# A change to a kernel

A Trainium2 kernel in Tile. Each change is traced through the code before it is run; then its result is given, and at the end why.

## The inputs

From the reference program:

~~~python
kernel_name = 'mk_decoder_preln_d4_seqx_r8_7e2dc1'
~~~

The reference program's inputs, by name, type and shape:

~~~text
x: float32 [4, 256, 128]
ctx_1024: float32 [4, 256, 128]
itok_BxS_0_511: int32 [4, 256]
L0_attn_W_Q: float32 [8, 128, 16]
L0_attn_W_K: float32 [8, 128, 16]
L0_attn_W_V: float32 [8, 128, 16]
L0_attn_W_G: float32 [128, 128]
L0_attn_W_O: float32 [128, 128]
L0_attn_gn_weight: float32 [128]
L0_attn_gn_bias: float32 [128]
L0_xattn_w_q: float32 [128, 128]
L0_xattn_w_kv: float32 [128, 16]
L0_xattn_w_concat: float32 [128, 128]
L0_ffn_router_w: float32 [16, 128]
L0_ffn_gate_up_proj: float32 [16, 128, 256]
L0_ffn_down_proj: float32 [16, 128, 128]
L0_ffn_shared_gate_w: float32 [512, 128]
L0_ffn_shared_up_w: float32 [512, 128]
L0_ffn_shared_down_w: float32 [128, 512]
L1_attn_q: float32 [128]
L1_attn_k: float32 [128]
L1_attn_log_decay: float32 [16]
L1_attn_norm_weight: float32 [128]
L1_attn_o_w: float32 [128, 128]
L1_xattn_w_kv_comp: float32 [128, 32]
L1_xattn_w_q_down: float32 [128, 48]
L1_xattn_w_q_up: float32 [48, 1024]
L1_xattn_w_q_rope: float32 [48, 1024]
L1_xattn_w_k_up: float32 [32, 1024]
L1_xattn_w_k_rope: float32 [32, 64]
L1_xattn_w_v_up: float32 [32, 1024]
L1_xattn_w_out: float32 [1024, 128]
L1_ffn_router_indices: int32 [256, 2]
L1_ffn_routing_weights: float32 [256, 8]
L1_ffn_gate_up_proj: float32 [8, 128, 256]
L1_ffn_gate_up_proj_bias: float32 [8, 256]
L1_ffn_down_proj: float32 [8, 128, 128]
L1_ffn_down_proj_bias: float32 [8, 128]
L2_attn_Wq: float32 [128, 128]
L2_attn_bq: float32 [128]
L2_attn_Wk: float32 [128, 128]
L2_attn_bk: float32 [128]
L2_attn_Wv: float32 [128, 128]
L2_attn_bv: float32 [128]
L2_attn_Wo: float32 [128, 128]
L2_attn_bo: float32 [128]
L2_xattn_Wq: float32 [128, 128]
L2_xattn_bq: float32 [128]
L2_xattn_Wk: float32 [128, 128]
L2_xattn_bk: float32 [128]
L2_xattn_Wv: float32 [128, 128]
L2_xattn_bv: float32 [128]
L2_xattn_Wo: float32 [128, 128]
L2_xattn_bo: float32 [128]
L2_ffn_ln1_w: float32 [128]
L2_ffn_ln1_b: float32 [128]
L2_ffn_w1: float32 [512, 128]
L2_ffn_b1: float32 [512]
L2_ffn_ln2_w: float32 [512]
L2_ffn_ln2_b: float32 [512]
L2_ffn_w2: float32 [128, 512]
L2_ffn_b2: float32 [128]
L3_attn_Wq: float32 [128, 1024]
L3_attn_bq: float32 [1024]
L3_attn_Wk: float32 [128, 1024]
L3_attn_bk: float32 [1024]
L3_attn_Wv: float32 [128, 1024]
L3_attn_bv: float32 [1024]
L3_attn_Wo: float32 [1024, 128]
L3_attn_bo: float32 [128]
L3_xattn_Wq: float32 [128, 128]
L3_xattn_bq: float32 [128]
L3_xattn_Wk: float32 [128, 128]
L3_xattn_bk: float32 [128]
L3_xattn_Wv: float32 [128, 128]
L3_xattn_bv: float32 [128]
L3_xattn_ln_g: float32 [128]
L3_xattn_ln_b: float32 [128]
L3_xattn_Wo: float32 [128, 128]
L3_xattn_bo: float32 [128]
L3_ffn_shared_up: float32 [512, 128]
L3_ffn_shared_gate: float32 [512, 128]
L3_ffn_shared_down: float32 [128, 512]
L3_ffn_routed_up: float32 [7, 512, 128]
L3_ffn_routed_gate: float32 [7, 512, 128]
L3_ffn_routed_down: float32 [7, 128, 512]
L3_ffn_router_w: float32 [7, 128]
~~~

## The kernel

This version passes the check below. Parts that the changes do not touch are left out, as marked.

~~~python
import math
from contextlib import ExitStack
import numpy as np
import concourse.bass as bass
import concourse.tile as tile
from concourse import mybir
from concourse._compat import with_exitstack
from concourse.masks import make_causal_mask, make_identity
F32 = mybir.dt.float32
F32R = mybir.dt.float32r
BF16 = mybir.dt.bfloat16
I32 = mybir.dt.int32
U32 = mybir.dt.uint32
AF = mybir.ActivationFunctionType
ALU = mybir.AluOpType
AX = mybir.AxisListType
P = 128
# ... lines 18 to 25 stand in the diff
    def add(self, name, a):
        a = np.asarray(a, np.float32)
        n = int(np.prod(a.shape[1:]))
        self.at[name] = (self.cols, a.shape)
        self.parts.append((self.cols, n, a))
        self.cols += n
    def array(self):
        out = np.zeros((P, self.cols), np.float32)
        for c, n, a in self.parts:
            out[: a.shape[0], c : c + n] = a.reshape(a.shape[0], n)
        return out
    def view(self, t, name):
        c, shape = self.at[name]
        v = t[: shape[0], c : c + int(np.prod(shape[1:]))]
        if len(shape) == 3:
            v = v.rearrange("p (a b) -> p a b", a=shape[1])
        elif len(shape) == 4:
            v = v.rearrange("p (a b c) -> p a b c", a=shape[1], b=shape[2])
        return v
def slots(w, heads, slot):
    w = np.asarray(w)
    w = w.reshape(w.shape[0], heads, -1)
    out = np.zeros((w.shape[0], heads, slot), w.dtype)
    out[:, :, : w.shape[2]] = w
    return out.reshape(w.shape[0], heads * slot)
def fourfold(w, heads):
    w = np.asarray(w)
    w = w.reshape(w.shape[0], heads, 1, 8)
    return np.broadcast_to(w, (w.shape[0], heads, 4, 8)).reshape(w.shape[0], heads * 32)
LOW_Q = np.tile(np.repeat([0.0, 1.0, 0.0, 1.0], 8), 4).reshape(P, 1).astype(np.float32)
LOW_K = np.tile(np.repeat([0.0, 0.0, 1.0, 1.0], 8), 4).reshape(P, 1).astype(np.float32)
def by_group(w):
    return np.ascontiguousarray(w.reshape(-1, P, w.shape[1]).transpose(1, 0, 2))
# ... lines 59 to 62 left out
def swap_pairs(w):
    return w.reshape(*w.shape[:-1], -1, 2)[..., ::-1].reshape(w.shape)
def xpos_tables():
    dh, half = 16, 8
    pos = np.arange(S, dtype=np.float64)
# ... lines 68 to 72 left out
    for sc in (scale, 1.0 / scale):
# ... lines 74 to 76 left out
        out.append(t.reshape(P, 2, S).astype(np.float32))
# ... lines 78 to 100 left out
def pack(a):
    s = {}
    q = s["L0A"] = Slab()
    for n in "QK":
        w = a[f"L0_attn_W_{n}"].transpose(1, 0, 2)
        q.add(n, slots(w, 8, 32).reshape(P, 2, P))
        q.add(n + "s", slots(swap_pairs(w), 8, 32).reshape(P, 2, P))
# ... lines 108 to 114 stand in the diff
    q.add("tQ", tq)
    q.add("tK", tk)
    decay = decay_table()
# ... lines 118 to 120 left out
    q = s["L0X"] = Slab()
# ... lines 122 to 126 left out
    q = s["C8"] = Slab()
# ... lines 128 to 137 left out
    al = np.zeros((4, 32, 4, S))
    slope = alibi_slopes().reshape(4, 4) * math.sqrt(8.0)
    for g in range(4):
        al[:, 2 * g : 2 * g + 2, g] = 1.0
        al[:, 8:10, g] = -slope[g][:, None, None] * np.arange(S)
    q = s["C8a"] = Slab()
    q.add("al", al.reshape(P, 4, S))
    m = s["M"] = Slab()
    m.add("iota", rows(np.arange(16)))
    m.add("r0", a["L0_ffn_router_w"].T)
    m.add("r3", a["L3_ffn_router_w"].T)
# ... lines 149 to 154 stand in the diff
        q.add("g", gu[4 * i : 4 * i + 4, :, :P].transpose(1, 0, 2))
        q.add("u", gu[4 * i : 4 * i + 4, :, P:].transpose(1, 0, 2))
        q.add("d", dn[4 * i : 4 * i + 4].transpose(1, 0, 2))
    def shared(name, g, u, d):
# ... lines 159 to 162 left out
    shared("L0F4", a["L0_ffn_shared_gate_w"], a["L0_ffn_shared_up_w"], a["L0_ffn_shared_down_w"])
    q = s["L1A"] = Slab()
# ... lines 165 to 170 left out
    q = s["L1K"] = Slab()
# ... lines 172 to 176 left out
    q = s["L1X"] = Slab()
# ... lines 178 to 183 left out
    q = s["L1Xa"] = Slab()
    q.add("qu", paired(a["L1_xattn_w_q_up"], 48))
    q.add("ku", paired(a["L1_xattn_w_k_up"], 32))
    q = s["L1Xb"] = Slab()
# ... lines 188 to 200 left out
    for n in ("attn", "xattn"):
        q = s["L2A" if n == "attn" else "L2X"] = Slab()
# ... lines 203 to 211 left out
    q = s["L2F"] = Slab()
    for n in ("b1", "ln2_w", "ln2_b"):
        q.add(n, rows(a["L2_ffn_" + n]))
    q = s["L2Fw"] = Slab()
# ... lines 216 to 219 left out
    for x in "qkv":
        q = s["L3A" + x] = Slab()
        q.add(x, a[f"L3_attn_W{x}"].reshape(P, 8, P))
    q = s["L3Ao"] = Slab()
    q.add("o", by_group(a["L3_attn_Wo"]))
    q = s["L3X"] = Slab()
    for x in "qkvo":
# ... lines 227 to 230 left out
    shared("L3F7", a["L3_ffn_shared_gate"], a["L3_ffn_shared_up"], a["L3_ffn_shared_down"])
    for e in range(7):
        shared(f"L3F{e}", a["L3_ffn_routed_gate"][e], a["L3_ffn_routed_up"][e], a["L3_ffn_routed_down"][e])
# ... lines 234 to 242 left out
def interleaved(*threads):
    live = [[0.0, i, g] for i, g in enumerate(threads)]
    while live:
# ... lines 246 to 251 left out
def tile_decoder(ctx: ExitStack, tc: tile.TileContext, slabs, dram, out):
    nc = tc.nc
    const = ctx.enter_context(tc.tile_pool(name="const", bufs=1))
    wts = ctx.enter_context(tc.tile_pool(name="wts", bufs=SLOTS))
    work = ctx.enter_context(tc.tile_pool(name="work", bufs=1))
    small = ctx.enter_context(tc.tile_pool(name="small", bufs=2))
    psum = ctx.enter_context(tc.tile_pool(name="psum", bufs=2, space=bass.MemoryType.PSUM))
# ... lines 259 to 265 left out
    class Weights:
        def __init__(self, name, tile, cuts=()):
            self.slab, self.t = slabs[name], tile
            n = self.slab.cols
            for c0, c1 in zip((0, *cuts), (*cuts, n)):
                nc.sync.dma_start(self.t[:, c0:c1], dram[name][:, c0:c1])
        def __getitem__(self, name):
            return self.slab.view(self.t, name)
# ... lines 274 to 297 stand in the diff
        t = const.tile([P, 4, P], F32, tag=f"x{hf}", name=f"x{hf}")
# ... lines 299 to 315 stand in the diff
    make_identity(nc, ident)
    ident16 = const.tile([P, P], BF16, tag="ident16", name="ident16")
    nc.vector.tensor_copy(ident16, ident)
    tri = const.tile([P, P], F32, tag="tri", name="tri")
    make_causal_mask(nc, tri, NEG)
    ones = const.tile([P, P], F32, tag="ones", name="ones")
    nc.gpsimd.memset(ones, 1.0)
    mhalf = const.tile([P, 1], F32, tag="mhalf", name="mhalf")
# ... lines 324 to 333 stand in the diff
            return work.tile(list(shape), dtype, tag=f"{tag}{hf}", bufs=2, name=f"{name}_{hf}")
        def gt(name, shape, dtype=F32):
            return work.tile(list(shape), dtype, tag=f"gt{hf}", bufs=2, name=f"{name}_{hf}")
        def one(tag, name, shape=(P, 4, P), bufs=1):
            return work.tile(list(shape), F32, tag=f"{tag}{hf}", bufs=bufs, name=f"{name}_{hf}")
        def sm(name, shape, dtype=F32):
            tag = f"sm{'x'.join(map(str, shape[1:]))}{dtype}_{hf}"
            return small.tile(list(shape), dtype, tag=tag, name=f"{name}_{hf}")
        def ps(name, shape=(P, 512), dtype=F32):
            return psum.tile(list(shape), dtype, tag="ps", name=f"{name}_{hf}")
        def sc_tile(name):
            return psum.tile([P, 2, 512], F32, tag="sc", name=f"{name}_{hf}")
        def av_tile(name, shape=(P, 512)):
            return psum.tile(list(shape), F32, tag=f"av{hf}", bufs=1, name=f"{name}_{hf}")
        def rsqrt(var, eps, scale=1.0):
            o = sm("ri", list(var.shape))
            nc.vector.tensor_scalar(o, var, scale, eps, ALU.mult, ALU.add)
            nc.gpsimd.tensor_tensor(o, o, mhalf.to_broadcast(list(var.shape)), ALU.pow)
# ... lines 352 to 369 left out
        def normalised(tiles=4):
# ... lines 371 to 373 left out
            yT = one("yT", "yT", (P, 512), 2)
            evac(yT[:, : tiles * P], pt)
            return yT
        def add_bias(bo):
            nc.gpsimd.tensor_tensor(x, x, bo.unsqueeze(1).to_broadcast([P, 4, P]), ALU.add)
        def add_batch(b, po):
            c = slice(2 * (b % 2), 2 * (b % 2) + 2)
            nc.vector.tensor_tensor(x[:, c, :], po, x[:, c, :], ALU.add)
        def batch(yT, b):
            return yT[:, (b % 2) * S : (b % 2 + 1) * S]
# ... lines 384 to 391 left out
        def retention():
            w, tb, dec = ring["L0A"], ring["L0T"], [ring["L0D0"], ring["L0D1"]]
            yT = normalised()
# ... lines 395 to 405 left out
            def project(b):
                qk = {}
                for n in "QK":
                    r = big("qt" if n == "Q" else "kt", f"r{n}{b}", [P, 2, S])
                    for g in range(2):
                        pq = ps(f"p{n}{b}_{g}", (P, 2, S))
                        nc.tensor.matmul(pq[:, 0, :], w[n][:, g, :], batch(yT, b), start=True, stop=True)
                        nc.tensor.matmul(pq[:, 1, :], w[n + "s"][:, g, :], batch(yT, b), start=True, stop=True)
                        m = t2(f"m{n}{b}_{g}", (P, 2, S))
# ... lines 415 to 418 left out
                for c in range(2):
                    nc.tensor.matmul(pv[:, c, :], batch(yT, b)[:, c * P : (c + 1) * P], w["V"], start=True, stop=True)
                v = big("v", f"rv{b}", [P, 2, P])
                evac(v, pv)
                return qk["Q"], qk["K"], v
            def scores(b, hp, f):
                q, k, _ = f
                sc = sc_tile(f"rs{b}_{hp}")
# ... lines 427 to 435 left out
                s = t4(f"rp{b}_{hp}", [P, 2, 3 * P])
# ... lines 437 to 441 left out
            def product(b, hp, f, s):
                v = f[2]
                if hp == 0:
                    ys[b] = av_tile(f"ry{b}", (P, 2, P))
                y = ys[b]
                for i in range(2):
                    h = slice((2 * hp + i) * 16, (2 * hp + i + 1) * 16)
                    nc.tensor.matmul(y[:, 0, h], s[:, i, 0:P], v[:, 0, h], start=True, stop=True)
                    nc.tensor.matmul(y[:, 1, h], s[:, i, P : 2 * P], v[:, 0, h], start=True, stop=False)
                    nc.tensor.matmul(y[:, 1, h], s[:, i, 2 * P : 3 * P], v[:, 1, h], start=False, stop=True)
                if hp == 3:
                    finish(b, y)
            def finish(b, y):
# ... lines 455 to 458 left out
                yc = t2(f"yc{b}", (P, 16, 16))
                nc.vector.tensor_tensor(yc, y3, mean.unsqueeze(2).to_broadcast([P, 16, 16]), ALU.subtract)
                sq = t2(f"sq{b}", (P, 16, 16))
# ... lines 462 to 465 left out
                yn = t2(f"yn{b}", (P, 2, P))
# ... lines 467 to 473 left out
                o = t2(f"ro{b}", (P, S))
                nc.vector.tensor_scalar(o, pt, gwb[:, 0:1], gwb[:, 1:2], ALU.mult, ALU.add)
# ... lines 476 to 482 stand in the diff
            yield 5
            waiting = None
            for b in batches:
                for hp in range(4):
                    s = scores(b, hp, f)
                    if waiting is not None:
                        product(*waiting)
                    waiting = (b, hp, f, s)
# ... lines 491 to 502 stand in the diff
            for n in ("lq", "lk", "lo", "sel", "one"):
                c8[n] = const.tile(
                    list(w[n].shape), F32R if n in ("sel", "one") else F32, tag=f"c8{n}", name=f"c8{n}"
                )
                nc.vector.tensor_copy(c8[n], w[n])
            ring.done("C8")
            c8["nm"] = []
            for i in range(2):
                m = const.tile([P, 2, P], F32R, tag=f"c8nm{i}", name=f"c8nm{i}")
                z = t2(f"c8z{i}", (P, 2, 4, 32))
# ... lines 513 to 515 left out
                c8["nm"].append(m)
        def halves(out, v, low, bias, low_bias):
            h = t2("half", v.shape, F32R)
            if bias is None:
                nc.scalar.activation(h, v, AF.Identity, scale=low)
                nc.vector.tensor_tensor(out, v, h.bitcast(F32), ALU.subtract)
            else:
                nc.scalar.activation(h, v, AF.Identity, scale=low, bias=low_bias)
# ... lines 524 to 540 stand in the diff
                g, r0 = u // 2, u % 2 * 2
                sc = sc_tile(f"{stage}sa{b}_{u}")
                if u == 0:
                    mx[b] = sm("mx8", [P, 2, 4, 4])
                for qc in range(2):
                    nk = (qc + 1) * P if causal else S
                    for i in range(2):
                        r = slice(32 * (r0 + i), 32 * (r0 + i) + 32)
                        o = sc[:, i, qc * S : qc * S + nk]
                        nc.tensor.matmul(
                            o, q(g)[r, qc * P : (qc + 1) * P], k(g)[r, :nk], start=True, stop=not causal
                        )
                        if causal:
                            nc.tensor.matmul(o, c8["one"][r, :], c8["al"][r, g, :nk], start=False, stop=True)
                if causal:
# ... lines 556 to 569 left out
                if u == 7:
                    m = c8["nm"][hf]
# ... lines 572 to 580 left out
                    pt = ps(f"{stage}nt{b}", (P, S))
                    for c in range(2):
                        nc.tensor.transpose(pt[:, c * P : (c + 1) * P], m[:, c, :].bitcast(F32), ident)
                    t = gt(f"{stage}nm{b}", [P, S], F32R)
                    nc.scalar.copy(t, pt)
                    nmT[b] = t
            def second(b, u):
                q, k = f[b]
                g, r0 = u // 2, u % 2 * 2
                sc = sc_tile(f"{stage}sb{b}_{u}")
                p = t4(f"{stage}p{b}_{u}", [P, 2, 2, S])
                for i in range(2):
                    r = slice(32 * (r0 + i), 32 * (r0 + i) + 32)
                    if causal:
                        for kc in range(2):
                            q0 = kc * P
                            o = sc[:, i, kc * S + q0 : kc * S + S]
                            nc.tensor.matmul(
                                o, c8["al"][r, g, kc * P : (kc + 1) * P], nmT[b][r, q0:], start=True, stop=False
# ... lines 600 to 632 left out
            def product(b, u, p):
                v = vs[b]
                g, r0 = u // 2, u % 2 * 2
                if u % 4 == 0:
                    avs[b] = av_tile(f"{stage}av{b}_{g}", (P, 2, S))
                if u == 0:
                    ots[b] = big("ot", f"{stage}o{b}", [P, 4, S])
                av = avs[b]
                for kc in range(2):
                    q0 = kc * P if causal else 0
                    for i in range(2):
                        r = 32 * (r0 + i)
                        nc.tensor.matmul(
                            av[r : r + 32, g % 2, q0:],
                            v(2 * u + i, kc),
                            p[:, i, kc, q0:],
                            start=(kc == 0),
                            stop=(kc == 1),
                        )
                if u % 4 == 3:
                    evac(ots[b][:, g - 1 : g + 1, :], av)
            def finish(b):
                ot = ots.pop(b)
                on = t2(f"{stage}on{b}", (P, 2, P))
                for c in range(2):
                    pt = ps(f"{stage}ot{b}_{c}", (P, 4, P))
                    for g in range(4):
                        nc.tensor.transpose(pt[:, g, :], ot[:, g, c * P : (c + 1) * P], ident)
# ... lines 661 to 669 left out
                pt = transposed(on, 2, f"{stage}oT{b}")
                o = t2(f"{stage}of{b}", (P, S))
                evac(o, pt)
                po = ps(f"{stage}po{b}", (P, 2, P))
                for c in range(2):
                    nc.tensor.matmul(po[:, c, :], o[:, c * P : (c + 1) * P], wo, start=True, stop=True)
                add_batch(b, po)
            f[batches[0]] = pre(batches[0])
# ... lines 678 to 680 left out
            for s in range(n + lead + 1):
                if s < n:
                    b, u = batches[s // 8], s % 8
                    first(b, u)
                    if s == 3:
                        yield 0.7
                        f[batches[1]] = pre(batches[1])
                        yield 2
                j = s - lead
                if 0 <= j < n:
                    b = batches[j // 8]
                    if j % 8 == 0:
                        vs[b] = values(b)
                    waiting.append((b, j % 8, second(b, j % 8)))
                if j >= 1:
                    done = waiting.pop(0)
                    product(*done)
                    if done[1] == 7:
                        yield 1
                        finish(done[0])
                yield 0.7 * (s < n) + 1.2 * (j >= 0)
        def cross0():
            w, c8 = ring["L0X"], shared["c8"]
            yT = normalised()
            yield 4
            def pre(b):
                qt = big("qt", f"xq{b}", [P, 4, S], F32R)
                per_group(
                    w["q"], batch(yT, b), 4, lambda g, pq: halves(qt[:, g : g + 2, :], pq, c8["lq"], None, None)
# ... lines 710 to 712 left out
                kt = big("kt", f"xk{b}", [P, S], F32R)
                halves(kt, pk, c8["lk"], None, None)
                return lambda g: qt[:, g, :], lambda g: kt
            def values(b):
                pv = ps(f"xpv{b}", (P, 2, 8))
                for c in range(2):
                    nc.tensor.matmul(pv[:, c, :], context(b)[:, c * P : (c + 1) * P], w["v"], start=True, stop=True)
# ... lines 720 to 731 stand in the diff
            def source(b):
                return context(b) if cross else batch(yT, b)
            def pre(b):
                qt = big("qt", f"{stage}q{b}", [P, 4, S], F32R)
                kt = big("kt", f"{stage}k{b}", [P, 4, S], F32R)
                def use(t, n):
                    def to(g, pq):
                        for j in range(2):
                            i = slice(g + j, g + j + 1)
                            halves(t[:, g + j, :], pq[:, j, :], c8["l" + n], w["b" + n][:, i], w["l" + n][:, i])
                    return to
                per_group(w["q"], batch(yT, b), 4, use(qt, "q"))
                per_group(w["k"], source(b), 4, use(kt, "k"))
                return lambda g: qt[:, g, :], lambda g: kt[:, g, :]
            def values(b):
                pv = ps(f"{stage}pv{b}", (P, 2, P))
                for c in range(2):
                    nc.tensor.matmul(pv[:, c, :], source(b)[:, c * P : (c + 1) * P], w["v"], start=True, stop=True)
                v = values8(f"{stage}v{b}", 16)
                for c in range(2):
                    nc.vector.tensor_tensor(
                        v[:, c, :, 0:8],
                        pv[:, c, :].rearrange("p (h d) -> p h d", d=8),
                        w["bv"].rearrange("p (h d) -> p h d", d=8),
# ... lines 756 to 774 stand in the diff
            pt = transposed(o.rearrange("p (t q) -> p t q", q=P), 4, "fT")
            nc.vector.tensor_tensor(x, pt.rearrange("p (t q) -> p t q", q=P), x, ALU.add)
# ... lines 777 to 783 stand in the diff
            pt = ps("cT")
            for t in range(4):
                nc.tensor.transpose(pt[:n, t * P : (t + 1) * P], cw[:, t, :], ident)
            cT = one("y", "cT", (P, 512))
            evac(cT[:n, :], pt[:n, :])
            return cT
        def experts0():
            yT = normalised()
            yield 4
            pl = ps("lg", (P, 4, 16))
            for t in range(4):
                nc.tensor.matmul(pl[:, t, :], yT[:, t * P : (t + 1) * P], wM["r0"], start=True, stop=True)
# ... lines 796 to 808 left out
            for t in range(4):
                nc.vector.tensor_scalar(
                    cw[:, t, :], wM["iota"], ixf[:, t : t + 1], sg[:, t : t + 1], ALU.is_equal, ALU.mult
# ... lines 812 to 836 stand in the diff
            e = sm("le", [P, 1])
            nc.vector.tensor_scalar(e, w["ld"], -1.0, 80.0, ALU.mult, ALU.min)
            nc.scalar.activation(e, e, AF.Exp)
# ... lines 840 to 845 left out
            nc.tensor.matmul(pq, w["same"], qk, start=True, stop=True)
            nc.vector.tensor_copy(cols[:, 0:1], pq)
            nc.vector.tensor_tensor(cols[:, 1:2], pq, w["nw"], ALU.mult)
            shared["lin"] = lam, cols
        def linear():
            w = ring["L1A"]
            if "lin" not in shared:
                linear_prepare(w)
            lam, cols = shared["lin"]
            yT = normalised()
            yield 4
            s = t2("ls", (P, 2, S))
            for b in range(2):
                nc.vector.tensor_tensor_scan(s[:, b, :], lam, yT[:, b * S : (b + 1) * S], 0.0, ALU.mult, ALU.add)
            s = s.rearrange("p b t -> p (b t)")
            sq = t2("lsq")
            nc.scalar.activation(sq, s, AF.Square, scale=cols[:, 0:1])
            o = t2("lo")
# ... lines 864 to 866 left out
            po = ps("lr", (P, 4, P))
# ... lines 868 to 870 left out
            for t in range(4):
                c = slice(t * P, (t + 1) * P)
                nc.tensor.matmul(po[:, t, :], o[:, c], w["o"], start=True, stop=True)
            rs = rsqrt(pm, 1e-6, 1.0 / D)
            for t in range(4):
                nc.vector.scalar_tensor_tensor(x[:, t, :], po[:, t, :], rs[:, t : t + 1], x[:, t, :], ALU.mult, ALU.add)
            ring.done("L1A")
            yield 4
        def latent_keys():
            w = ring["L1K"]
# ... lines 881 to 888 left out
            none = const.tile([P, 2, 8], F32, tag="lnone", name="lnone")
# ... lines 890 to 893 left out
            mask = const.tile([P, 8, 3], F32, tag="lmask", name="lmask")
            nc.vector.tensor_scalar(mask, ok, -NEG, NEG, ALU.mult, ALU.add)
            nc.vector.tensor_scalar(s, s, 0.0, 257.0, ALU.max, ALU.min)
            at = sm("lat", [P, 2, 8])
            for b in range(B):
                nc.vector.tensor_scalar(at[:, 0, 2 * b : 2 * b + 2], s[:, 2 * b : 2 * b + 2], 258.0 * b, None, ALU.add)
            nc.vector.tensor_tensor(at[:, 1], s, w["t"], ALU.subtract)
            ati = const.tile([P, 2, 8], I32, tag="lati", name="lati")
            nc.vector.tensor_copy(ati, at)
            uT = const.tile([P, 24, P], F32, tag="luT", name="luT")
            kv = const.tile([P, 8, 3, 32], F32, tag="lkv", name="lkv")
            def fetch(i):
                got = []
# ... lines 907 to 916 left out
            got = [fetch(0), fetch(1)]
# ... lines 918 to 926 left out
            for b in range(B):
                mb = t2(f"lmb{b}", (P, P))
                nc.vector.tensor_copy(mb, mean[:, b : b + 1].to_broadcast([P, P]))
                nc.tensor.matmul(pm[:, b, :], mb, w["kvc"], start=True, stop=True)
            mkv = const.tile([P, B, 32], F32, tag="lmkv", name="lmkv")
            evac(mkv, pm)
            yield 4
            for i in range(8):
                rows3, turns = got.pop(0)
                pt = transposed(rows3.rearrange("p (j f) -> p j f", j=3), 3, f"lrT{i}")
                rT = t2(f"lrTs{i}", (P, 3, P))
# ... lines 938 to 941 left out
                u = t2(f"lu{i}", (P, 3, P))
                cos, sin = (turns[:, 192 * k : 192 * k + 192].rearrange("p (j f) -> p j f", j=3) for k in range(2))
                m = t2(f"lm{i}", (P, 2, 3, 64))
# ... lines 945 to 953 left out
                if i + 2 < 8:
                    got.append(fetch(i + 2))
                yield 2
                pu = ps(f"luT{i}", (P, 3 * P))
# ... lines 958 to 961 left out
            shared["keys"] = mask, uT, kv
            ring.done("L1K")
        def latent_prepare(w, wa, wb):
# ... lines 965 to 974 left out
            wo = const.tile([P, 4, P], F32, tag="mwo", name="mwo")
            for g in range(4):
                for pr in range(2):
                    po = ps(f"mo{g}_{pr}", (P, P))
                    for j in (pr, pr + 2):
                        h = 4 * g + j
                        r = slice(64 * (h % 2), 64 * (h % 2) + 64)
                        nc.tensor.matmul(
                            po[32 * j : 32 * j + 32, :], wb["vu"][r, h // 2, :], wb["o"][r, h // 2, :], start=True, stop=True
                        )
                    for j in (pr, pr + 2):
                        evac(wo[32 * j : 32 * j + 32, g, :], po[32 * j : 32 * j + 32, :])
                yield 2
# ... lines 988 to 994 stand in the diff
            mask, uT, kv = shared["keys"]
            scale = 1.0 / math.sqrt(128.0)
            g = w["g"].rearrange("p (a b) c -> p a (b c)", a=2)
            yT = normalised()
            yield 4
            pq = ps("lq", (P, 4, 48))
            for t in range(4):
                nc.tensor.matmul(pq[:, t, :], yT[:, t * P : (t + 1) * P], w["qd"], start=True, stop=True)
# ... lines 1003 to 1006 left out
            for t in range(4):
                i = 4 * hf + t
                for j in range(3):
                    pc = sc_tile(f"lc{i}_{j}")
                    for a in range(2):
                        nc.tensor.matmul(pc[:, a, 0:384], uT[:96, 3 * i + j, :], g[:96, a, :], start=True, stop=True)
                    m = t4(f"lpr{i}_{j}", [P, 2, 8, 48])
# ... lines 1014 to 1016 left out
                        qd[:, t, :].unsqueeze(1).unsqueeze(1).to_broadcast([P, 2, 8, 48]),
                        ALU.mult,
# ... lines 1019 to 1025 stand in the diff
            s4 = sco.rearrange("p t j h -> p t h j")
            mx, rec = sm("lmx", [P, 64]), sm("lrc", [P, 64])
            def over(v):
# ... lines 1029 to 1034 left out
            nc.vector.tensor_tensor(s4, s4, over(rec).unsqueeze(3).to_broadcast([P, 4, 16, 3]), ALU.mult)
            yield 3
            for t in range(4):
# ... lines 1038 to 1044 stand in the diff
                        sco[:, t, j, :].unsqueeze(2).to_broadcast([P, 16, 32]),
                        kv[:, i, j, :].unsqueeze(1).to_broadcast([P, 16, 32]),
                        ALU.mult,
                    )
                    zs.append(z)
# ... lines 1050 to 1052 left out
                zT = t2(f"lzs{i}", (P, 4, P))
                nc.scalar.copy(zT.rearrange("p g t -> p (g t)"), pt)
                po = ps(f"lpo{i}", (P, P))
                for gg in range(4):
                    nc.tensor.matmul(po, zT[:, gg, :], wo[:, gg, :], start=(gg == 0), stop=(gg == 3))
                nc.vector.tensor_tensor(x[:, t, :], po, x[:, t, :], ALU.add)
                yield 3
        def experts1():
            w = wM
            yT = normalised(2)
# ... lines 1063 to 1076 left out
            cT = one("y", "c8Ts", (P, S))
            evac(cT[:8, :], pt[:8, :])
            pb = ps("p8b", (P, 2, P))
            for t in range(2):
                nc.tensor.matmul(pb[:, t, :], cT[:8, t * P : (t + 1) * P], w["bd"], start=True, stop=True)
# ... lines 1082 to 1084 left out
            for e in range(8):
                wp, i = ring[f"L1F{e // 4}"], e % 4
                gu = sc_tile("gu1")
                nc.tensor.matmul(gu[:, 0, :S], wp["g"][:, i, :], yT[:, :S], start=True, stop=True)
                nc.tensor.matmul(gu[:, 1, :S], wp["u"][:, i, :], yT[:, :S], start=True, stop=True)
                g = t2("g1", (P, S))
                nc.vector.tensor_scalar(g, gu[:, 0, :S], w["bg"][:, e : e + 1], 7.0, ALU.add, ALU.min)
                sg = t2("sg1", (P, S))
                nc.scalar.activation(sg, g, AF.Tanh, scale=0.5 * 1.702)
                u = t2("u1", (P, S))
# ... lines 1095 to 1097 left out
                h = t2("h1", (P, S))
# ... lines 1099 to 1101 left out
                for t in range(2):
                    nc.tensor.matmul(pd[:, t, :], h[:, t * P : (t + 1) * P], wp["d"][:, i, :], start=True, stop=True)
# ... lines 1104 to 1108 left out
            ring.done("L1F0", "L1F1")
# ... lines 1110 to 1143 left out
        def ternary():
# ... lines 1145 to 1165 left out
            for t in range(4):
                if t % 2 == 0:
                    hs.append(big("kt", f"bh{t}", [P, 2, 512]))
                    gs.append(t4(f"bg{t}", [P, 2, 512]))
# ... lines 1170 to 1175 left out
            for t in range(4):
                z2 = t2(f"bn{t}", (P, 1, 512))
# ... lines 1178 to 1185 left out
                q2T = t2(f"bq2{t}", (P, 512), BF16)
                nc.scalar.copy(q2T, pt2)
                po = ps(f"bo{t}", (P, P))
                for c in range(4):
                    nc.tensor.matmul(
                        po,
# ... lines 1192 to 1196 left out
                nc.vector.scalar_tensor_tensor(x[:, t, :], po, dq2, x[:, t, :], ALU.mult, ALU.add)
                yield 4
            ring.done("L2Fw", "L2F")
        def heads64():
            wq, wk, wv, wo = (ring["L3A" + n][n] for n in "qkvo")
            yT = normalised()
            add_bias(wM["bo3"])
            yield 4
            for b in batches:
                src = batch(yT, b)
                qt, kt = ([big(n, f"h{n}{b}_{i}", [P, 4, S]) for i in range(2)] for n in ("qt", "kt"))
                ot = [big("ot", f"ho{b}_{i}", [P, 4, S]) for i in range(2)]
                v = [big("v", f"hv{b}_{c}", [P, 1024]) for c in range(2)]
                def use_q(g, pq):
                    for j in range(2):
                        nc.vector.tensor_scalar(
                            qt[g // 4][:, g % 4 + j, :], pq[:, j, :], wM["b3q"][:, g + j : g + j + 1], 0.125, ALU.add, ALU.mult
                        )
                def use_k(g, pk):
                    for j in range(2):
                        nc.scalar.activation(
                            kt[g // 4][:, g % 4 + j, :], pk[:, j, :], AF.Identity, bias=wM["b3k"][:, g + j : g + j + 1]
# ... lines 1219 to 1224 left out
                for c in range(2):
                    for n in range(2):
                        pv = ps(f"hpv{b}_{c}{n}")
                        nc.tensor.matmul(
                            pv, src[:, c * P : (c + 1) * P], wvf[:, 512 * n : 512 * n + 512], start=True, stop=True
# ... lines 1230 to 1235 stand in the diff
                        for i in range(2):
                            r = slice(64 * i, 64 * i + 64)
                            nc.tensor.matmul(
                                sc[:, i, qc * S : (qc + 1) * S],
                                qt[hp // 4][r, hp % 4, qc * P : (qc + 1) * P],
                                kt[hp // 4][r, hp % 4, :],
# ... lines 1242 to 1248 left out
                    p = t4(f"h6p{b}_{hp}", [P, 2, 2, S])
# ... lines 1250 to 1267 left out
                def product(hp, p):
                    av = av_tile(f"h6av{b}_{hp}", (P, S))
                    pts = []
                    for i in range(2):
                        pt = ps(f"h6pt{b}_{hp}_{i}")
                        for kc in range(2):
                            for qc in range(2):
                                nc.tensor.transpose(
                                    pt[:, kc * S + qc * P : kc * S + qc * P + P], p[:, i, qc, kc * P : (kc + 1) * P], ident
                                )
                        t = t2(f"h6pT{b}_{hp}_{i}")
                        evac(t, pt)
                        pts.append(t)
                    for kc in range(2):
                        for i in range(2):
                            nc.tensor.matmul(
                                av[64 * i : 64 * i + 64, :],
                                v[kc][:, 128 * hp + 64 * i : 128 * hp + 64 * i + 64],
                                pts[i][:, kc * S : (kc + 1) * S],
                                start=(kc == 0),
                                stop=(kc == 1),
                            )
                    nc.vector.tensor_scalar(ot[hp // 4][:, hp % 4, :], av, wM["b3v"][:, hp : hp + 1], None, ALU.add)
                waiting = None
                for hp in range(8):
                    p = scores(hp)
                    yield 2
                    if waiting is not None:
                        product(*waiting)
                    waiting = (hp, p)
                    yield 3.3
                product(*waiting)
                yield 3.3
                po = ps(f"hpo{b}", (P, 2, P))
                for c in range(2):
                    for g in range(8):
                        nc.tensor.matmul(
                            po[:, c, :], ot[g // 4][:, g % 4, c * P : (c + 1) * P], wo[:, g, :], start=(g == 0), stop=(g == 7)
# ... lines 1306 to 1312 stand in the diff
            add_bias(w["bo"])
            yield 4
            prj = {}
            for n in "qkv":
                pp = ps(f"a{n}", (P, 4, P))
                for t in range(4):
                    src = yT if n == "q" else ctxT[:, 512 * hf : 512 * hf + 512]
                    nc.tensor.matmul(pp[:, t, :], src[:, t * P : (t + 1) * P], w[n], start=True, stop=True)
                r = one("yT", "ask", (P, 4, P), 2) if n == "k" else big("v" if n == "q" else "ot", f"as{n}", [P, 4, P])
# ... lines 1322 to 1325 left out
            for t in range(4):
                q = prj["q"][:, t, :].rearrange("p (h d) -> p h d", d=8)
                k = prj["k"][:, t, :].rearrange("p (h d) -> p h d", d=8)
                for i in range(2):
                    m = big("qt", f"am{t}{i}", [P, 8, 16, 8])
# ... lines 1331 to 1349 left out
            for t in range(4):
                v = prj["v"][:, t, :].rearrange("p (g d) -> p d g", d=8)
                for i in range(2):
                    m = big("kt", f"aw{t}{i}", [P, 8, 8, 16])
# ... lines 1354 to 1363 left out
            z = t2("az", (P, 4, P))
# ... lines 1365 to 1367 left out
            zT = t2("azs")
            nc.vector.tensor_scalar(zT, pt, w["lg"], w["lb"], ALU.mult, ALU.add)
            po = ps("apo", (P, 4, P))
            for t in range(4):
                nc.tensor.matmul(po[:, t, :], zT[:, t * P : (t + 1) * P], w["o"], start=True, stop=True)
            nc.vector.tensor_tensor(x, po, x, ALU.add)
            ring.done("L3X")
            yield 3
        def experts3():
            yT = normalised()
            yield 4
            pl = ps("lg3", (P, 4, 7))
            for t in range(4):
                nc.tensor.matmul(pl[:, t, :], yT[:, t * P : (t + 1) * P], wM["r3"], start=True, stop=True)
# ... lines 1382 to 1409 left out
            for t in range(4):
                for j, c in ((0, cw), (1, c1)):
                    nc.vector.tensor_scalar(
                        c[:, t, :], wM["iota"][:, 0:8], ixf[:, t, j : j + 1], tv[:, t, j : j + 1], ALU.is_equal, ALU.mult
                    )
# ... lines 1415 to 1454 stand in the diff
            yield from heads64()
            yield from across_heads()
            yield from experts3()
        return run()
    interleaved(half(0), half(1))
def kernel(**inputs):
    import concourse.bacc as _bacc
    import concourse.tile as _tile
    from concourse.bass_utils import run_bass_kernel_spmd as _run
    slabs, plain = pack({k: np.asarray(v) for k, v in inputs.items()})
    nc = _bacc.Bacc("TRN2", target_bir_lowering=False, num_devices=1)
    arrays, dram = {}, {}
    for name, a in [*plain.items(), *((n, s.array()) for n, s in slabs.items())]:
        a = np.ascontiguousarray(a)
        arrays[f"in_{name}_dram"] = a
        dram[name] = nc.dram_tensor(f"in_{name}_dram", a.shape, mybir.dt.from_np(a.dtype), kind="ExternalInput").ap()
    out = nc.dram_tensor("out_0_dram", (B, S, D), F32, kind="ExternalOutput").ap()
    with _tile.TileContext(nc) as tc:
        tile_decoder(tc, slabs, dram, out)
    r = _run(nc, [arrays], core_ids=[0])
    return r.results[0]["out_0_dram"]
~~~

## The check

Each version is built for the chip and then run in the instruction-level simulator with its race detector on. The run must end, and the outputs must be finite and agree with the reference within bounds. A version can fail by a data race, a semaphore race, a deadlock, NaN or inf, wrong values, a read of memory that it has not written, or a refusal by the build. The simulator fills memory that was never written with NaN and refuses most reads of bytes that still belong to an earlier tile. Tile gives a tile its slot at its first write; tiles of one tag take their slots in the order in which the code first writes them, while other ready work may be reordered; a deadlock over slots is found when the kernel is built.

## Change 1, to the kernel above

~~~diff
--- before.py
+++ after.py
@@ -18,8 +18,8 @@
 B, S, D = 4, 256, 128
 NEG = -1.0e30
 MAGIC = 12582912.0
-SLOT, SLOTS = 1552, 8
-HOLD = 55.0
+SLOT, SLOTS = 1552, 4
+HOLD = 80.0
 class Slab:
     def __init__(self):
         self.cols, self.at, self.parts = 0, {}, []
@@ -108,7 +108,6 @@
     tq, tk = xpos_tables()
     q.add("V", a["L0_attn_W_V"].transpose(1, 0, 2).reshape(P, P))
     q.add("G", a["L0_attn_W_G"])
-    q.add("O", a["L0_attn_W_O"])
     q.add("gw", column(a["L0_attn_gn_weight"]))
     q.add("gb", column(a["L0_attn_gn_bias"]))
     q = s["L0T"] = Slab()
@@ -149,6 +148,7 @@
     for x in "qkv":
         m.add("b3" + x, column(a[f"L3_attn_b{x}"]))
     m.add("bo3", rows(a["L3_attn_bo"]))
+    m.add("O", a["L0_attn_W_O"])
     gu, dn = a["L0_ffn_gate_up_proj"], a["L0_ffn_down_proj"]
     for i in range(4):
         q = s[f"L0F{i}"] = Slab()
@@ -274,24 +274,26 @@
     def kept(name):
         return Weights(name, const.tile([P, slabs[name].cols], F32, tag=f"w_{name}", name=f"w_{name}"))
     class Ring:
-        def __init__(self, order):
-            self.order, self.got, self.left, self.n = order, {}, [u for _, u in order], 0
-            self.at = {name: i for i, (name, _) in enumerate(order)}
+        def __init__(self, hf, order):
+            self.hf, self.order, self.got, self.n = hf, order, {}, 0
+            self.at = {name: i for i, name in enumerate(order)}
+            self.free = [False] * len(order)
             self.pump()
         def pump(self):
-            while self.n < len(self.order) and (self.n < SLOTS or self.left[self.n - SLOTS] == 0):
-                name = self.order[self.n][0]
-                slab = name.split("#")[0]
-                cuts = (slabs[slab].at["V"][0],) if slab == "L0A" else ()
-                self.got[name] = Weights(slab, wts.tile([P, SLOT], F32, tag="wts", name=f"w_{name.replace('#', '_')}"), cuts)
+            while self.n < len(self.order) and (self.n < SLOTS or self.free[self.n - SLOTS]):
+                name = self.order[self.n]
+                cuts = (slabs[name].at["V"][0],) if name == "L0A" else ()
+                dtype = F32R if name == "al" else F32
+                t = wts.tile([P, SLOT], dtype, tag=f"wts{self.hf}", name=f"w_{name}_{self.hf}")
+                self.got[name] = t if name == "al" else Weights(name, t, cuts)
                 self.n += 1
         def __getitem__(self, name):
             assert name in self.got, name
             return self.got[name]
         def done(self, *names):
             for name in names:
-                self.left[self.at[name]] -= 1
-                assert self.left[self.at[name]] >= 0, name
+                assert not self.free[self.at[name]], name
+                self.free[self.at[name]] = True
             self.pump()
     xs = []
     for hf in range(2):
@@ -299,17 +301,14 @@
         nc.sync.dma_start(t, dram["x"][2 * hf : 2 * hf + 2].rearrange("b (c p) d -> p (b c) d", p=P))
         xs.append(t)
     segi = const.tile([P, 8], I32, tag="segi", name="segi")
-    ring = Ring(
-        [("L0A", 2), ("L0T", 2), ("L0D0", 2), ("L0D1", 2)]
-        + [("L1K", 1), ("C8", 1), ("L0X", 2)]
-        + [(f"L0F{i}#{hf}", 1) for hf in range(2) for i in (4, 0, 1, 2, 3)]
-        + [("L1A", 2), ("L1X", 2), ("L1Xa", 1), ("L1Xb", 1), ("L1F0", 1), ("L1F1", 1)]
-        + [("C8a", 1), ("L2A", 2), ("L2X", 2), ("L2Fw", 2), ("L2F", 2)]
-        + [("L3Aq", 2), ("L3Ak", 2), ("L3Av", 2), ("L3Ao", 2), ("L3X", 2)]
-        + [(f"L3F{e}#{hf}", 1) for hf in range(2) for e in (7, 0, 1, 2, 3, 4, 5, 6)]
-    )
+    first_half = ["L0A", "L0T", "L0D0", "L0D1", "C8", "L0X"]
+    first_half += [f"L0F{i}" for i in (4, 0, 1, 2, 3)]
+    first_half += ["L1A", "L1Xa", "L1Xb", "L1F0", "L1F1", "C8a", "al", "L2A", "L2X", "L2Fw", "L2F"]
+    first_half += ["L3Aq", "L3Ak", "L3Av", "L3Ao", "L3X"] + [f"L3F{e}" for e in (7, 0, 1, 2, 3, 4, 5, 6)]
+    alone = ("C8", "L1Xa", "L1Xb", "L1F0", "L1F1")
+    rings = [Ring(0, first_half), Ring(1, ["L1K"] + [n for n in first_half if n not in alone])]
     nc.sync.dma_start(segi, dram["seg"])
-    wM = kept("M")
+    wM, wX = kept("M"), kept("L1X")
     ctxT = const.tile([P, B * S], F32, tag="ctxT", name="ctxT")
     nc.sync.dma_start(ctxT, dram["ctxT"])
     ident = const.tile([P, P], F32, tag="ident", name="ident")
@@ -324,10 +323,10 @@
     nc.gpsimd.memset(mhalf, -0.5)
     shared = {}
     def half(hf):
-        x = xs[hf]
+        x, ring = xs[hf], rings[hf]
         batches = (2 * hf, 2 * hf + 1)
         def t2(name, shape=(P, 512), dtype=F32):
-            return work.tile(list(shape), dtype, tag=f"t2_{hf}", bufs=5, name=f"{name}_{hf}")
+            return work.tile(list(shape), dtype, tag=f"t2_{hf}", bufs=4, name=f"{name}_{hf}")
         def t4(name, shape):
             return work.tile(list(shape), F32, tag=f"t4_{hf}", bufs=2, name=f"{name}_{hf}")
         def big(tag, name, shape, dtype=F32):
@@ -476,7 +475,7 @@
                 nc.gpsimd.tensor_tensor(o, o, gts[b], ALU.mult)
                 po = ps(f"rpo{b}", (P, 2, P))
                 for c in range(2):
-                    nc.tensor.matmul(po[:, c, :], o[:, c * P : (c + 1) * P], w["O"], start=True, stop=True)
+                    nc.tensor.matmul(po[:, c, :], o[:, c * P : (c + 1) * P], wM["O"], start=True, stop=True)
                 add_batch(b, po)
             f = project(batches[0])
             gate(batches[0])
@@ -491,12 +490,13 @@
                     if hp == 2 and b == batches[0]:
                         f_next = project(b + 1)
                         gate(b + 1)
+                        ring.done("L0A", "L0T")
                         yield 5
                     yield 3
                 f = f_next
             product(*waiting)
             yield 3
-            ring.done("L0A", "L0T", "L0D0", "L0D1")
+            ring.done("L0D0", "L0D1")
         def prepare8():
             w = ring["C8"]
             c8 = shared["c8"] = {}
@@ -524,17 +524,17 @@
                 nc.vector.scalar_tensor_tensor(out, v, bias, h.bitcast(F32), ALU.add, ALU.subtract)
         def alibi8():
             w = ring["C8a"]
-            al = shared["c8"]["al"] = const.tile([P, 4, S], F32R, tag="luT", name="al")
+            al = ring["al"][:, 0:1024].rearrange("p (g s) -> p g s", g=4)
             for g in range(0, 4, 2):
                 halves(al[:, g : g + 2, :], w["al"][:, g : g + 2, :], shared["c8"]["lo"], None, None)
             ring.done("C8a")
+            return al
         def values8(name, heads):
             v = big("v", name, [P, 2, heads, 32])
             nc.gpsimd.memset(v, 0.0)
             nc.gpsimd.memset(v[:, :, :, 8:9], 1.0)
             return v
-        def attention8(stage, pre, values, wo, causal=False):
-            c8 = shared["c8"]
+        def attention8(stage, c8, pre, values, wo, causal=False):
             f, vs, nmT, mx, ots, avs = {}, {}, {}, {}, {}, {}
             def first(b, u):
                 q, k = f[b]
@@ -720,12 +720,12 @@
                 v = values8(f"xv{b}", 1)
                 nc.vector.tensor_copy(v[:, :, 0, 0:8], pv)
                 return lambda h, kc: v[:, kc, 0, :]
-            yield from attention8("x0", pre, values, w["o"])
+            yield from attention8("x0", c8, pre, values, w["o"])
             ring.done("L0X")
         def heads16(stage, slab, causal, cross):
             w, c8 = ring[slab], shared["c8"]
-            if causal and "al" not in c8:
-                alibi8()
+            if causal:
+                c8 = dict(c8, al=alibi8())
             yT = normalised()
             add_bias(w["bo"])
             yield 4
@@ -756,19 +756,37 @@
                         ALU.add,
                     )
                 return lambda h, kc: v[:, kc, h, :]
-            yield from attention8(stage, pre, values, w["o"], causal)
-            ring.done(slab)
-        def gate_up(wg, wu, src_g, src_u):
+            yield from attention8(stage, c8, pre, values, w["o"], causal)
+            ring.done(slab, *["al"] * causal)
+        def gate_up(n, wg, wu, src_g, src_u):
             gu = sc_tile("gu")
             nc.tensor.matmul(gu[:, 0, :], wg, src_g, start=True, stop=True)
             nc.tensor.matmul(gu[:, 1, :], wu, src_u, start=True, stop=True)
-            h = t2("h")
+            h = big(("qt", "kt")[n % 2], "h", [P, 512])
             nc.scalar.copy(h, gu[:, 0, :])
             sl = t2("sl")
             nc.scalar.activation(sl, gu[:, 0, :], AF.Tanh, scale=0.5)
             nc.vector.tensor_tensor(h, h, gu[:, 1, :], ALU.mult)
             nc.vector.scalar_tensor_tensor(h, sl, 1.0, h, ALU.add, ALU.mult)
             return h
+        def through(slab, acc, jobs, cost):
+            down = []
+            def product(last):
+                q, k, wd, h, first = down.pop(0)
+                nc.tensor.matmul(acc, wd, h, start=first, stop=last)
+                if k == 3:
+                    ring.done(f"{slab}{q}")
+            for n, (p, i, source) in enumerate(jobs):
+                wp = ring[f"{slab}{p}"]
+                h = gate_up(n, wp["g"][:, i, :], wp["u"][:, i, :], *source())
+                down.append((p, i, wp["d"][:, i, :], h, n == 0))
+                if len(down) > 2:
+                    product(False)
+                yield cost
+            product(False)
+            product(True)
+            add_half(acc)
+            yield 2
         def add_half(acc):
             o = t2("fo")
             nc.scalar.mul(o, acc, 0.5)
@@ -777,7 +795,7 @@
         def weighted(cT, e, n, yT):
             bc = ps("bc")
             nc.tensor.matmul(bc, ident[:n, e : e + 1].to_broadcast([n, P]), cT[:n, :], start=True, stop=True)
-            xe = t2("xe")
+            xe = big("ot", "xe", [P, 512])
             nc.vector.tensor_tensor(xe, bc, yT, ALU.mult)
             return xe
         def combine_T(cw, n):
@@ -812,25 +830,10 @@
                 )
             cT = combine_T(cw, 16)
             yield 4
-            acc = av_tile("acc0")
-            jobs = [(4, i, None) for i in range(4)] + [(p, i, 4 * p + i) for p in range(4) for i in range(4)]
-            down = []
-            for n, (p, i, e) in enumerate(jobs):
-                wp = ring[f"L0F{p}#{hf}"]
-                xe = yT if e is None else weighted(cT, e, 16, yT)
-                h = gate_up(wp["g"][:, i, :], wp["u"][:, i, :], xe, xe)
-                down.append((p, i, wp["d"][:, i, :], h))
-                if n:
-                    q, k, *d = down.pop(0)
-                    nc.tensor.matmul(acc, *d, start=(n == 1), stop=False)
-                    if k == 3:
-                        ring.done(f"L0F{q}#{hf}")
-                yield 3.4
-            q, k, *d = down.pop(0)
-            nc.tensor.matmul(acc, *d, start=False, stop=True)
-            ring.done(f"L0F{q}#{hf}")
-            add_half(acc)
-            yield 2
+            jobs = [(4, i, lambda: (yT, yT)) for i in range(4)]
+            for e in range(16):
+                jobs.append((e // 4, e % 4, lambda e=e: (weighted(cT, e, 16, yT),) * 2))
+            yield from through("L0F", av_tile("acc0"), jobs, 3.4)
         def linear_prepare(w):
             lam = const.tile([P, S], F32, tag="lam", name="lam")
             cols = const.tile([P, 2], F32, tag="lcols", name="lcols")
@@ -988,7 +991,7 @@
             ring.done("L1Xa", "L1Xb")
             shared["mwo"] = wo
         def latent():
-            w = ring["L1X"]
+            w = wX
             if "mwo" not in shared:
                 yield from latent_prepare(w, ring["L1Xa"], ring["L1Xb"])
             wo = shared["mwo"]
@@ -1019,7 +1022,6 @@
                     )
                     nc.vector.tensor_reduce(sco[:, t, j, :], m.rearrange("p a h d -> p (a h) d"), AX.X, ALU.add)
                     yield 2.2
-            ring.done("L1X")
             s3 = sco.rearrange("p t j h -> p (t j) h")
             mk = mask[:, 4 * hf : 4 * hf + 4, :].rearrange("p t j -> p (t j)")
             nc.vector.tensor_tensor(s3, s3, mk.unsqueeze(2).to_broadcast([P, 12, 16]), ALU.add)
@@ -1038,7 +1040,7 @@
                 i = 4 * hf + t
                 zs = []
                 for j in range(3):
-                    z = t2(f"lz{i}_{j}", (P, 16, 32))
+                    z = big(("qt", "kt", "v")[j], f"lz{i}_{j}", [P, 16, 32])
                     eng = nc.gpsimd if j == 0 else nc.vector
                     eng.tensor_tensor(
                         z,
@@ -1230,6 +1232,8 @@
                         )
                         evac(v[c][:, 512 * n : 512 * n + 512], pv)
                 yield 4
+                if b == batches[1]:
+                    ring.done("L3Aq", "L3Ak", "L3Av")
                 def scores(hp):
                     sc = sc_tile(f"h6sc{b}_{hp}")
                     for qc in range(2):
@@ -1306,7 +1310,7 @@
                         )
                 add_batch(b, po)
                 yield 3.5
-            ring.done(*("L3A" + n for n in "qkvo"))
+            ring.done("L3Ao")
         def across_heads():
             w = ring["L3X"]
             yT = normalised()
@@ -1415,40 +1419,27 @@
             nc.vector.tensor_tensor(cw, cw, c1, ALU.add)
             cT = combine_T(cw, 8)
             yield 6
-            acc = av_tile("acc3")
-            down = []
-            for e in (7, 0, 1, 2, 3, 4, 5, 6):
-                wp = ring[f"L3F{e}#{hf}"]
-                xe = yT if e == 7 else weighted(cT, e, 8, yT)
-                for i in range(4):
-                    h = gate_up(wp["g"][:, i, :], wp["u"][:, i, :], yT, xe)
-                    down.append((e, i, wp["d"][:, i, :], h))
-                    if len(down) > 1:
-                        q, k, *d = down.pop(0)
-                        nc.tensor.matmul(acc, *d, start=(q == 7 and k == 0), stop=False)
-                        if k == 3:
-                            ring.done(f"L3F{q}#{hf}")
-                    yield 2.7
-            q, k, *d = down.pop(0)
-            nc.tensor.matmul(acc, *d, start=False, stop=True)
-            ring.done(f"L3F{q}#{hf}")
-            add_half(acc)
-            yield 2
+            xe = {7: yT}
+            def source(e, i):
+                if i == 0 and e != 7:
+                    xe[e] = weighted(cT, e, 8, yT)
+                return yT, xe[e]
+            jobs = [(e, i, lambda e=e, i=i: source(e, i)) for e in (7, 0, 1, 2, 3, 4, 5, 6) for i in range(4)]
+            yield from through("L3F", av_tile("acc3"), jobs, 2.7)
             nc.sync.dma_start(out[2 * hf : 2 * hf + 2].rearrange("b (c p) d -> p (b c) d", p=P), x)
         def run():
+            if hf == 1:
+                yield from latent_keys()
+                yield HOLD
+            yield from retention()
             if hf == 0:
                 prepare8()
-            else:
-                yield from latent_keys()
-            yield from retention()
             yield from cross0()
             yield from experts0()
             yield from linear()
             yield from latent()
             if hf == 0:
                 yield from experts1()
-            else:
-                yield HOLD
             yield from heads16("a2", "L2A", True, False)
             yield from heads16("x2", "L2X", False, True)
             yield from ternary()
~~~

### Trace

1. Hunks in order.
- `SLOTS` 8 to 4, now per half; `HOLD` 55 to 80.
- `O` moves from slab `L0A` to slab `M`.
- `Ring` becomes one per half: tags `wts0` and `wts1`, a `free` list, and an entry `al` with no DMA.
- `L1X` becomes const tile `wX`.
- `t2` goes from 5 to 4 buffers.
- Retention reads `wM["O"]` and releases `L0A`, `L0T` early.
- `al` moves from const tag `luT` to a ring slot. `attention8` takes `c8`.
- `h` moves to tags `qt`/`kt`, `xe` to `ot`. New `through` lags two jobs.
- `experts0` and `experts3` use `through`. `lz` tiles move to `qt`, `kt`, `v`.
- `heads64` releases q, k and v early. `run` moves `HOLD`, `prepare8` and `latent_keys`.

2. Ring arithmetic. Tile n is pumped only when `self.free[self.n - SLOTS]` holds, and pumping stops at the first refusal, so every index up to n-4 has been released. At most four entries are unreleased against four slots.

3. Half 0 indices: L0A 0, L0T 1, L0D0 2, L0D1 3, C8 4, L0X 5, L0F4 6, L0F0..L0F3 7-10, L1A 11, L1Xa 12, L1Xb 13, L1F0 14, L1F1 15, C8a 16, al 17, L2A 18, L2X 19, L2Fw 20, L2F 21, L3Aq..L3Ao 22-25, L3X 26, L3F7 27, L3F0..L3F6 28-34. Can `assert name in self.got` fire? C8 needs 0 free, which the mid-retention release gives. L0F3 needs L0F4 free: product of job 3 runs at n=5, and L0F3 is first read at n=16. L2A needs L1F0 and L2X needs L1F1, both freed by `experts1`. L3Aq..L3Ao need 18-21, all freed by the end of `ternary`. L3F2 needs L3X; L3F3 needs L3F7, freed at job 5 and read at job 16. Every name is present at its read.

4. Half 1: L1K 0, L0A 1, L0T 2, L0D0 3, L0D1 4, L0X 5, L0F 6-10, L1A 11, C8a 12, al 13, L2A 14, L2X 15, L2Fw 16, L2F 17. L0D1 waits for L1K, released at the end of `latent_keys`, which precedes `dec`. L2X needs L1A, freed in `linear`. L2Fw needs C8a, freed in `alibi8`. No assertion fires here either.

5. The unusual entry is `al`: it is pumped without a write, and L2A and L2X are written by DMA before it. Does that overfill the tag? At `alibi8` in half 0, the written and still needed tiles are C8a, L2A and L2X. The fourth slot belongs to an entry ≤15, already released. `al` is written before `ring.done("C8a")`, so L2Fw's DMA comes later in the code. Four live at most; no cycle. Its matmuls read only `[:, 0:1024]`, filled by two `halves` calls of 512 columns each, before any `attention8` read. The tile is F32R, as the const was.

6. Early `ring.done("L0A", "L0T")` follows `project(b + 1)` and `gate(b + 1)`. `finish` reads `gwb`, whose definition is left out. If it is a view of L0A, a DMA into L0A's slot merely waits for that read, and `finish` depends on nothing in C8 or L0X. The slot's release follows all its readers, so neither stale bytes nor a cycle results. The output weight no longer lives there: `wM["O"]`, 128 by 128, is loaded by `kept("M")` at start.

7. `through`, 20 jobs. n=0 and n=1 append. n=2 appends, then product(0) with `first=True`, so start is set. n=19 leaves jobs 18 and 19; `product(False)`, then `product(True)` gives stop. For 32 jobs the same holds. One start and one stop per bank. Every k==3 releases its slab once, the last by `product(True)`.

8. `h` buffers: n=2 writes `qt` while h0 in `qt` is unread and h1 is in `kt`. Two buffers hold h0 and h2; product(0) comes before h4 is written. No cycle. Sizes: 2 KiB inside tags that already hold 4 KiB tiles. `xe` in `ot`: in `experts3`, one lasts four jobs and the next takes the second buffer. The `e=e, i=i` defaults bind the loop values; sources are called in order, so `xe[e]` is set at i==0.

9. `t2` at 4: is a fifth tile live anywhere printed? The experts now hold only `sl`; `lz` has left, so latent holds `zT`. `experts1` has `g1`, `sg1`, `u1`, `h1`: exactly four, and h is read by the `pd` matmuls before the next trip. Linear has three (`ls`, `lsq`, `lo`). Retention's yc, sq, yn, ro chain fits when older ones die; `heads64` holds two `pT`. Some allocations in `latent_keys`, `ternary`, `experts1` and `finish` lie in omitted lines, so this stays open to that extent.

10. `lz` tags: one tile per tag per t, each with two buffers, consumed within that t. Even if one omitted tile sits in such a tag, one buffer rotates.

11. Cross-half names, by yields. Half 1: `latent_keys` about 25, then 80, so retention starts near 105 and `cross0` near 145. Half 0 ends retention near 40 and runs `prepare8`, so `shared["c8"]` exists. Half 0 reaches `latent` near 165, with `keys` set near 25. Half 1 reaches `latent` near 270, after half 0 set `mwo` near 180, so `ring["L1Xa"]` is never asked of ring 1. `al` is private per half; `luT` now serves only `uT`.

12. PSUM: `sc` 2×2 banks, `ps` 2, `av0` and `av1` 1 each: 8 banks, unchanged. The two-job lag keeps no `sc` tile, since `h` is in SBUF when `gate_up` returns.

13. Space: `wts` stays 8 × 6208 bytes. `t2` gives back 2 × 2048 bytes if its largest tile is 512 fp32 columns. M adds 512 bytes. `wX` adds at least 768 + 48 columns (3264 bytes), at most one slot (6208), since L1X fitted `SLOT`. Net between -320 and +2624 bytes; the total cannot be formed from the printed lines.

14. `heads64` releases wq, wk and wv after batch two's projections; `scores` reads only `qt` and `kt`, and `wo` is released last. `wX` is loaded in full by `kept`, and no printed line still reads `ring["L1X"]`.

15. Weighing: nothing printed yields a cycle, a missing tile or a changed value. The riskiest new access is `al`, first written after its ring successors; it is closed by the limit of four unreleased entries and by `ring.done("C8a")` standing after its writes. Residual risk is a fifth live `t2` tile or SBUF space, both in omitted lines. Forecast: it passes.

Verdict before the run: it passes the check (chance of passing: 80 in 100).

### Result

The version passed the check. It also gave the right result on a Trainium2 chip.

## Why change 1 passed

A near version deadlocked:

~~~text
DeadlockException: Deadlock detected!
Tile x2v0_0_4174 (needed by I-4175, InstMemset from kernel.py::532) is waiting for a slot of tag 'v0' of pool 'work' (bufs=2); all of that tag's slots are held by a2v0_0_3396, a2v1_0_3680.
Tile al_3060 (needed by I-3063, InstTensorTensor from kernel.py::520) is waiting for a slot of tag 'luT' of pool 'const' (bufs=1); all of that tag's slots are held by luT_168.
Tile w_L2F_0_3067 (needed by I-3068, InstDMACopy from kernel.py::271) is waiting for a slot of tag 'wts0' of pool 'wts' (bufs=4); all of that tag's slots are held by w_C8a_0_2215, w_L2A_0_2217, w_L2Fw_0_3058, w_L2X_0_3056.
[cut]
~~~

From that version to this one (the hunks that bear on the fault; one other is left out):

~~~diff
--- before.py
+++ after.py
@@ -284,6 +284,7 @@
                 name = self.order[self.n]
                 cuts = (slabs[name].at["V"][0],) if name == "L0A" else ()
-                t = wts.tile([P, SLOT], F32, tag=f"wts{self.hf}", name=f"w_{name}_{self.hf}")
-                self.got[name] = Weights(name, t, cuts)
+                dtype = F32R if name == "al" else F32
+                t = wts.tile([P, SLOT], dtype, tag=f"wts{self.hf}", name=f"w_{name}_{self.hf}")
+                self.got[name] = t if name == "al" else Weights(name, t, cuts)
                 self.n += 1
         def __getitem__(self, name):
@@ -303,7 +304,7 @@
     first_half = ["L0A", "L0T", "L0D0", "L0D1", "C8", "L0X"]
     first_half += [f"L0F{i}" for i in (4, 0, 1, 2, 3)]
-    first_half += ["L1A", "L1Xa", "L1Xb", "L1F0", "L1F1", "C8a", "L2A", "L2X", "L2Fw", "L2F"]
+    first_half += ["L1A", "L1Xa", "L1Xb", "L1F0", "L1F1", "C8a", "al", "L2A", "L2X", "L2Fw", "L2F"]
     first_half += ["L3Aq", "L3Ak", "L3Av", "L3Ao", "L3X"] + [f"L3F{e}" for e in (7, 0, 1, 2, 3, 4, 5, 6)]
-    alone = ("C8", "L1Xa", "L1Xb", "L1F0", "L1F1", "C8a")
+    alone = ("C8", "L1Xa", "L1Xb", "L1F0", "L1F1")
     rings = [Ring(0, first_half), Ring(1, ["L1K"] + [n for n in first_half if n not in alone])]
     nc.sync.dma_start(segi, dram["seg"])
@@ -524,8 +525,9 @@
         def alibi8():
             w = ring["C8a"]
-            al = shared["c8"]["al"] = const.tile([P, 4, S], F32R, tag="luT", name="al")
+            al = ring["al"][:, 0:1024].rearrange("p (g s) -> p g s", g=4)
             for g in range(0, 4, 2):
                 halves(al[:, g : g + 2, :], w["al"][:, g : g + 2, :], shared["c8"]["lo"], None, None)
             ring.done("C8a")
+            return al
         def values8(name, heads):
             v = big("v", name, [P, 2, heads, 32])
@@ -720,10 +721,10 @@
                 nc.vector.tensor_copy(v[:, :, 0, 0:8], pv)
                 return lambda h, kc: v[:, kc, 0, :]
-            yield from attention8("x0", pre, values, w["o"])
+            yield from attention8("x0", c8, pre, values, w["o"])
             ring.done("L0X")
         def heads16(stage, slab, causal, cross):
             w, c8 = ring[slab], shared["c8"]
-            if causal and "al" not in c8:
-                alibi8()
+            if causal:
+                c8 = dict(c8, al=alibi8())
             yT = normalised()
             add_bias(w["bo"])
@@ -756,6 +757,6 @@
                     )
                 return lambda h, kc: v[:, kc, h, :]
-            yield from attention8(stage, pre, values, w["o"], causal)
-            ring.done(slab)
+            yield from attention8(stage, c8, pre, values, w["o"], causal)
+            ring.done(slab, *["al"] * causal)
         def gate_up(n, wg, wu, src_g, src_u):
             gu = sc_tile("gu")
~~~

The easiest place to break is where `al` lives. Half 1 now yields `HOLD`, 80, before `retention()`, so by yield counts half 0 reaches `alibi8` near 220 plus `experts1`, while half 1 reaches `latent` near 270 and reads `uT` there.

The near version gave `al` the const tag `luT`, with one buffer. Its message shows `al_3060` waiting on `luT_168`, `L2F` waiting on a ring full with `C8a`, and `x2v0` waiting on `a2v0` and `a2v1`, which cannot be consumed without `al`.

The edge back is cut from the message. Likely it is the psum tags `sc` and `ps`, shared by both halves: half 0's causal scores come first in code order, so half 1's `latent` cannot get the slots it needs to release `uT`. In the old kernel `HOLD` stood after `latent()`, which likely put half 1's `uT` reads before that point.

`al = ring["al"][:, 0:1024]` removes the wait across halves. Each half has its own slot. C8a, al, L2A and L2X fill four, and `ring.done("C8a")` follows the writes of `al`.

The deciding rule comes from the message: a first write waits until its tag has a slot.

The trace in hindsight. The forecast was right. Steps 5 and 11 decided it: four live ring entries, and "`luT` now serves only `uT`". The cycle that a shared `luT` would close under the moved `HOLD` was not traced. One clause of step 9 is incomplete: the experts also take `fo` from `t2`, in `add_half`, but only after the last product, when no `sl` is still needed, so its conclusion stands. Step 11 assumes how `interleaved` weighs yields, whose body is left out; step 9 leaves `t2` open and step 13 the space total. The result settles those doubts: the build found space and no slot cycle, and the chip run was right.

To carry over. When a change delays one of two interleaved threads, check each single-buffer tag that both use: the last reader of the old tile must not now come after the other thread's first write of the new one where that reader depends on work behind that write, as it can through PSUM tags that the threads share.
